# Separate padding values for the source and target arrays of the edge list in a four-layer GNN kernel

A Trainium2 kernel in raw Bass, reviewed for correctness before it was run.

## The reference

~~~python
import numpy as np
import jax
import jax.numpy as jnp
def _softmax(x, axis=-1):
    return jax.nn.softmax(x, axis=axis)
def _gelu(x):
    return jax.nn.gelu(x, approximate=True)
def _silu(x):
    return jax.nn.silu(x)
def _sigmoid(x):
    return jax.nn.sigmoid(x)
def _layernorm(x, axis=-1, eps=1e-05):
    m = jnp.mean(x, axis=axis, keepdims=True)
    v = jnp.var(x, axis=axis, keepdims=True)
    return (x - m) / jnp.sqrt(v + eps)
def _scatter_add(tgt, idx, src, axis=0):
    return tgt.at[idx].add(src)
def _segment_sum(src, seg, n):
    return jax.ops.segment_sum(src, seg, n)
kernel_name = 'mk_gnn_preln_d4_gnn_r8_81ebe8'
def setup_inputs(seed: int=0):
    np.random.seed(seed)
    _w = jnp.asarray
    def _rec_inputs():
        import jax
        import jax.numpy as jnp
        _gk = jax.random.key(seed)
        x = -0.000202 + 1 * jax.random.normal(jax.random.fold_in(_gk, 1), (12500, 64), jnp.float32)
        _s = jax.random.randint(jax.random.fold_in(_gk, 2), (100000,), 0, 12500, jnp.int32)
        _d = jax.random.randint(jax.random.fold_in(_gk, 3), (100000,), 0, 12500, jnp.int32)
        _loop = jnp.arange(12500, dtype=jnp.int32)
        src = jnp.concatenate([_s, _d, _loop])
        dst = jnp.concatenate([_d, _s, _loop])
        _o = jnp.argsort(dst, stable=True)
        src = src[_o]
        dst = dst[_o]
        edge_attr_64 = -5.16925e-05 + 1.00005 * jax.random.normal(jax.random.fold_in(_gk, 13), (212500, 64), jnp.float32)
        edge_weight = jax.random.uniform(jax.random.fold_in(_gk, 15), (212500,), jnp.float32, 0.0, 1)
        return (x, src, dst, edge_attr_64, edge_weight)
    x, src, dst, edge_attr_64, edge_weight = _rec_inputs()
    def _L0_gnn_setup():
        import jax, jax.numpy as jnp
        import numpy as np
        N = 12500
        E = 200000
        IN_F = 64
        OUT_F = 64
        BN_EPS = 1e-05
        def _t_o_inv_perm(n):
            idx = np.arange(n)
            p = idx * 4 % n + idx * 4 // n
            inv = np.empty(n, dtype=np.int64)
            inv[p] = idx
            return (p, inv)
        def make_hamilton(weight):
            r, i, j, k = jnp.split(weight, 4, axis=1)
            hamilton = jnp.concatenate([jnp.concatenate([r, -i, -j, -k], axis=1), jnp.concatenate([i, r, -k, j], axis=1), jnp.concatenate([j, k, r, -i], axis=1), jnp.concatenate([k, -j, i, r], axis=1)], axis=0)
            return hamilton
        key = jax.random.key(seed)
        ks = jax.random.split(key, 5)
        x = jax.random.normal(ks[0], (N, IN_F), dtype=jnp.float32)
        edge_row = jax.random.randint(ks[1], (E,), 0, N, dtype=jnp.int64)
        edge_col = jax.random.randint(ks[2], (E,), 0, N, dtype=jnp.int64)
        edge_val = jax.random.uniform(ks[3], (E,), dtype=jnp.float32)
        stdv = np.sqrt(6.0 / (IN_F // 4 + OUT_F))
        weight = jax.random.uniform(ks[4], (IN_F // 4, OUT_F), minval=-stdv, maxval=stdv, dtype=jnp.float32)
        gamma = jnp.ones((OUT_F,), dtype=jnp.float32)
        beta = jnp.zeros((OUT_F,), dtype=jnp.float32)
        return {'x': x, 'edge_row': edge_row, 'edge_col': edge_col, 'edge_val': edge_val, 'weight': weight, 'gamma': gamma, 'beta': beta}
    _L0_gnn_all = _L0_gnn_setup()
    _L0_gnn_in = {k: v for k, v in _L0_gnn_all.items() if k in ('weight', 'gamma', 'beta')}
    del _L0_gnn_all
    def _L1_gnn_setup():
        import jax, jax.numpy as jnp
        import numpy as np
        N_NODES = 12500
        N_EDGES = 156250
        D_IN = 64
        D_OUT = 64
        key = jax.random.key(seed)
        k1, k2, k3, k4 = jax.random.split(key, 4)
        features = jax.random.normal(k1, (N_NODES, D_IN), dtype=jnp.float32)
        limit = float(np.sqrt(6.0 / (D_IN + D_OUT)))
        weight = jax.random.uniform(k2, (D_IN, D_OUT), minval=-limit, maxval=limit, dtype=jnp.float32)
        bias = jnp.zeros((D_OUT,), dtype=jnp.float32)
        src = jax.random.randint(k3, (N_EDGES,), 0, N_NODES, dtype=jnp.int32)
        dst = jax.random.randint(k4, (N_EDGES,), 0, N_NODES, dtype=jnp.int32)
        return {'features': features, 'weight': weight, 'bias': bias, 'src': src, 'dst': dst, 'n_nodes': N_NODES}
    _L1_gnn_all = _L1_gnn_setup()
    _L1_gnn_in = {k: v for k, v in _L1_gnn_all.items() if k in ('weight', 'bias')}
    del _L1_gnn_all
    def _L2_gnn_setup():
        import jax, jax.numpy as jnp
        import numpy as np
        N_NODES = 12500
        N_EDGES = 200000
        D = 64
        key = jax.random.key(seed)
        ks = jax.random.split(key, 7)
        x = jax.random.normal(ks[0], (N_NODES, D), dtype=jnp.float32)
        edge_index = jax.random.randint(ks[1], (2, N_EDGES), 0, N_NODES, dtype=jnp.int64)
        edge_attr = jax.random.normal(ks[2], (N_EDGES, D), dtype=jnp.float32)
        s = 1.0 / np.sqrt(D)
        W1 = jax.random.normal(ks[3], (D, D), dtype=jnp.float32) * s
        b1 = jnp.zeros((D,), dtype=jnp.float32)
        W2 = jax.random.normal(ks[4], (D, D), dtype=jnp.float32) * s
        b2 = jnp.zeros((D,), dtype=jnp.float32)
        return {'x': x, 'edge_index': edge_index, 'edge_attr': edge_attr, 'W1': W1, 'b1': b1, 'W2': W2, 'b2': b2}
    _L2_gnn_all = _L2_gnn_setup()
    _L2_gnn_in = {k: v for k, v in _L2_gnn_all.items() if k in ('W1', 'b1', 'W2', 'b2')}
    del _L2_gnn_all
    def _L3_gnn_setup():
        import jax, jax.numpy as jnp
        import numpy as np
        EPS = 1e-05
        def _bn(h, g, b):
            m = h.mean(axis=0)
            v = ((h - m) ** 2).mean(axis=0)
            return (h - m) * jax.lax.rsqrt(v + EPS) * g + b
        key = jax.random.key(seed)
        ks = jax.random.split(key, 12)
        N, E, G = (6250, 100000, 16)
        Dn = De = Du = Dout = 64
        x = jax.random.normal(ks[0], (N, Dn), jnp.float32)
        edge_index = jax.random.randint(ks[1], (2, E), 0, N, jnp.int64)
        edge_attr = jax.random.normal(ks[2], (E, De), jnp.float32)
        u = jax.random.normal(ks[3], (G, Du), jnp.float32)
        batch = jnp.sort(jax.random.randint(ks[4], (N,), 0, G, jnp.int64))
        s = lambda k, i, o: jax.random.normal(k, (i, o), jnp.float32) * (1.0 / np.sqrt(i))
        return {'x': x, 'edge_index': edge_index, 'edge_attr': edge_attr, 'u': u, 'batch': batch, 'W1a': s(ks[5], Dn + De, Dout), 'g1a': jnp.ones((Dout,)), 'b1a': jnp.zeros((Dout,)), 'W1b': s(ks[6], Dout, Dout), 'g1b': jnp.ones((Dout,)), 'b1b': jnp.zeros((Dout,)), 'W2a': s(ks[7], Dn + Dout + Du, Dout), 'g2a': jnp.ones((Dout,)), 'b2a': jnp.zeros((Dout,)), 'W2b': s(ks[8], Dout, Dout), 'g2b': jnp.ones((Dout,)), 'b2b': jnp.zeros((Dout,))}
    _L3_gnn_all = _L3_gnn_setup()
    _L3_gnn_in = {k: v for k, v in _L3_gnn_all.items() if k in ('u', 'W1a', 'g1a', 'b1a', 'W1b', 'g1b', 'b1b', 'W2a', 'g2a', 'b2a', 'W2b', 'g2b', 'b2b')}
    del _L3_gnn_all
    return {'x': x, 'src': src, 'dst': dst, 'edge_attr_64': edge_attr_64, 'edge_weight': edge_weight, 'L0_gnn_weight': _L0_gnn_in['weight'], 'L0_gnn_gamma': _L0_gnn_in['gamma'], 'L0_gnn_beta': _L0_gnn_in['beta'], 'L1_gnn_weight': _L1_gnn_in['weight'], 'L1_gnn_bias': _L1_gnn_in['bias'], 'L2_gnn_W1': _L2_gnn_in['W1'], 'L2_gnn_b1': _L2_gnn_in['b1'], 'L2_gnn_W2': _L2_gnn_in['W2'], 'L2_gnn_b2': _L2_gnn_in['b2'], 'L3_gnn_u': _L3_gnn_in['u'], 'L3_gnn_W1a': _L3_gnn_in['W1a'], 'L3_gnn_g1a': _L3_gnn_in['g1a'], 'L3_gnn_b1a': _L3_gnn_in['b1a'], 'L3_gnn_W1b': _L3_gnn_in['W1b'], 'L3_gnn_g1b': _L3_gnn_in['g1b'], 'L3_gnn_b1b': _L3_gnn_in['b1b'], 'L3_gnn_W2a': _L3_gnn_in['W2a'], 'L3_gnn_g2a': _L3_gnn_in['g2a'], 'L3_gnn_b2a': _L3_gnn_in['b2a'], 'L3_gnn_W2b': _L3_gnn_in['W2b'], 'L3_gnn_g2b': _L3_gnn_in['g2b'], 'L3_gnn_b2b': _L3_gnn_in['b2b']}
def reference(x, src, dst, edge_attr_64, edge_weight, L0_gnn_weight, L0_gnn_gamma, L0_gnn_beta, L1_gnn_weight, L1_gnn_bias, L2_gnn_W1, L2_gnn_b1, L2_gnn_W2, L2_gnn_b2, L3_gnn_u, L3_gnn_W1a, L3_gnn_g1a, L3_gnn_b1a, L3_gnn_W1b, L3_gnn_g1b, L3_gnn_b1b, L3_gnn_W2a, L3_gnn_g2a, L3_gnn_b2a, L3_gnn_W2b, L3_gnn_g2b, L3_gnn_b2b):
    import jax
    import jax.numpy as jnp
    def _L0_gnn_ref(x, edge_row, edge_col, edge_val, weight, gamma, beta):
        import jax, jax.numpy as jnp
        import numpy as np
        N = 12500
        E = 200000
        IN_F = 64
        OUT_F = 64
        BN_EPS = 1e-05
        def _t_o_inv_perm(n):
            idx = np.arange(n)
            p = idx * 4 % n + idx * 4 // n
            inv = np.empty(n, dtype=np.int64)
            inv[p] = idx
            return (p, inv)
        def make_hamilton(weight):
            r, i, j, k = jnp.split(weight, 4, axis=1)
            hamilton = jnp.concatenate([jnp.concatenate([r, -i, -j, -k], axis=1), jnp.concatenate([i, r, -k, j], axis=1), jnp.concatenate([j, k, r, -i], axis=1), jnp.concatenate([k, -j, i, r], axis=1)], axis=0)
            return hamilton
        n_in = x.shape[1]
        n_out = weight.shape[1]
        hamilton = make_hamilton(weight)
        _, inv_in = _t_o_inv_perm(n_in)
        _, inv_out = _t_o_inv_perm(n_out)
        hamilton = hamilton[inv_in][:, inv_out]
        support = x @ hamilton
        msg = edge_val[:, None] * support[edge_col]
        out = jax.ops.segment_sum(msg, edge_row, num_segments=x.shape[0])
        mean = jnp.mean(out, axis=0)
        var = jnp.mean((out - mean) ** 2, axis=0)
        y = gamma * (out - mean) * jax.lax.rsqrt(var + BN_EPS) + beta
        return jnp.tanh(y)
    def _L1_gnn_ref(features, weight, bias, src, dst, n_nodes):
        import jax, jax.numpy as jnp
        import numpy as np
        N_NODES = 12500
        N_EDGES = 156250
        D_IN = 64
        D_OUT = 64
        ones_e = jnp.ones(src.shape[0], dtype=features.dtype)
        deg_out = jnp.maximum(jax.ops.segment_sum(ones_e, src, num_segments=n_nodes), 1.0)
        deg_in = jnp.maximum(jax.ops.segment_sum(ones_e, dst, num_segments=n_nodes), 1.0)
        h = features * (deg_out ** (-0.5))[:, None] @ weight
        rst = jax.ops.segment_sum(h[src], dst, num_segments=n_nodes)
        rst = rst * (deg_in ** (-0.5))[:, None] + bias
        return rst
    def _L2_gnn_ref(x, edge_index, edge_attr, W1, b1, W2, b2):
        import jax, jax.numpy as jnp
        import numpy as np
        N_NODES = 12500
        N_EDGES = 200000
        D = 64
        src = edge_index[0]
        dst = edge_index[1]
        msg = jax.nn.relu(x[src] + edge_attr)
        agg = jax.ops.segment_sum(msg, dst, num_segments=x.shape[0])
        h = x + agg
        h = jax.nn.relu(h @ W1 + b1)
        return h @ W2 + b2
    def _L3_gnn_ref(x, edge_index, edge_attr, u, batch, W1a, g1a, b1a, W1b, g1b, b1b, W2a, g2a, b2a, W2b, g2b, b2b):
        import jax, jax.numpy as jnp
        import numpy as np
        EPS = 1e-05
        def _bn(h, g, b):
            m = h.mean(axis=0)
            v = ((h - m) ** 2).mean(axis=0)
            return (h - m) * jax.lax.rsqrt(v + EPS) * g + b
        N = x.shape[0]
        row, col = (edge_index[0], edge_index[1])
        h = jnp.concatenate([x[col], edge_attr], axis=1)
        h = jax.nn.relu(_bn(h @ W1a, g1a, b1a))
        h = _bn(h @ W1b, g1b, b1b)
        seg = jax.ops.segment_sum(h, row, num_segments=N)
        cnt = jax.ops.segment_sum(jnp.ones((h.shape[0],), h.dtype), row, num_segments=N)
        agg = seg / jnp.maximum(cnt, 1.0)[:, None]
        h2 = jnp.concatenate([x, agg, u[batch]], axis=1)
        h2 = jax.nn.relu(_bn(h2 @ W2a, g2a, b2a))
        return _bn(h2 @ W2b, g2b, b2b)
    edge_index = jnp.stack([src, dst])
    batch0 = jnp.zeros((12500,), jnp.int32)
    h = jnp.maximum(_layernorm(x, axis=-1), 0.0)
    x = x + _L0_gnn_ref(h, src, dst, edge_weight, L0_gnn_weight, L0_gnn_gamma, L0_gnn_beta)
    h = jnp.maximum(_layernorm(x, axis=-1), 0.0)
    x = x + _L1_gnn_ref(h, L1_gnn_weight, L1_gnn_bias, src, dst, 12500)
    h = jnp.maximum(_layernorm(x, axis=-1), 0.0)
    x = x + _L2_gnn_ref(h, edge_index, edge_attr_64, L2_gnn_W1, L2_gnn_b1, L2_gnn_W2, L2_gnn_b2)
    h = jnp.maximum(_layernorm(x, axis=-1), 0.0)
    x = x + _L3_gnn_ref(h, edge_index, edge_attr_64, L3_gnn_u, batch0, L3_gnn_W1a, L3_gnn_g1a, L3_gnn_b1a, L3_gnn_W1b, L3_gnn_g1b, L3_gnn_b1b, L3_gnn_W2a, L3_gnn_g2a, L3_gnn_b2a, L3_gnn_W2b, L3_gnn_g2b, L3_gnn_b2b)
    return x
_drawn_inputs = setup_inputs
def setup_inputs(seed=0):
    import zlib
    import numpy as np
    out = dict(_drawn_inputs(seed))
    spreads = {'L0_gnn_gamma': (1.0, 0.6),
     'L0_gnn_beta': (0.0, 0.1),
     'L1_gnn_bias': (0.0, 0.1),
     'L2_gnn_b1': (0.0, 0.8),
     'L2_gnn_b2': (0.0, 0.718),
     'L3_gnn_g1a': (1.0, 0.6),
     'L3_gnn_b1a': (0.0, 0.8),
     'L3_gnn_g1b': (1.0, 0.6),
     'L3_gnn_b1b': (0.0, 0.8),
     'L3_gnn_g2a': (1.0, 0.6),
     'L3_gnn_b2a': (0.0, 0.8),
     'L3_gnn_g2b': (1.0, 0.6),
     'L3_gnn_b2b': (0.0, 0.753)}
    factors = {'L3_gnn_u': 8.0}
    for name, (base, spread) in spreads.items():
        noise = np.random.default_rng([zlib.crc32(name.encode()), seed]).standard_normal(out[name].shape)
        drawn = base * np.exp(spread * noise) if base else spread * noise
        out[name] = jnp.asarray(drawn.astype(out[name].dtype))
    for name, factor in factors.items():
        out[name] = (out[name] * factor).astype(out[name].dtype)
    return out
~~~

## The kernel before

This version passed the check below.

Parts that the change does not touch are left out, as marked.

~~~python
from contextlib import ExitStack
import concourse.bass as bass
from concourse import mybir
F32 = mybir.dt.float32
I32 = mybir.dt.int32
I16 = mybir.dt.int16
ALU = mybir.AluOpType
ACT = mybir.ActivationFunctionType
AX = mybir.AxisListType.X
ENG = mybir.EngineType
P = 128
N = 12500
E = 212500
D = 64
NB = -(-N // P)
NP = NB * P
LAST = N - (NB - 1) * P
NT = -(-E // P)
TC = -(-NT // P)
EP = TC * P * P
PAD_NODE = NP - 1
U = 32
K = -(-(NT + NB - 1) // U) * U
IT = K // U
KC = -(-K // P)
RW = D + 1
REP = 8
ACC_ROWS = NP + P
Q = NB // 2
GP = 7
GROUPS = Q // GP
EPS = 1e-5
CLEARS = 3
CLEAR = ACC_ROWS // P // CLEARS * RW
CLEAR_AT = NB * RW - CLEAR
assert ACC_ROWS // P % CLEARS == 0 and CLEAR_AT >= 2 * NT - 1
SLOTS = 8
RUNS = U // SLOTS
WEIGHTS = ("hamilton", "l1", "l2a", "l2b", "l3_h", "l3_b", "l3_x", "l3_agg", "l3_out")
VECTORS = ("gamma", "beta", "l2_b1", "l2_b2", "l3_u", "g2a", "b2a", "g2b", "b2b", "scale", "shift")
ROWS = ("l1_bias", "g1a", "b1a", "g1b", "b1b")
class Memory:
    pass
SERIAL = []
def new_semaphore(nc, name):
    SERIAL.append(name)
    return nc.alloc_semaphore(name=f"{name}_{len(SERIAL)}")
def sems(nc, *names):
    return {n: new_semaphore(nc, n) for n in names}
def ring(nc, name, n):
    return [new_semaphore(nc, f"{name}{i}_") for i in range(n)]
def node_rows(ap, lo, hi):
    return ap[lo * P:hi * P, :].rearrange("(b p) f -> p b f", p=P)
def allocate(nc, ctx):
    def sb(name, shape, dt=F32):
        return ctx.enter_context(nc.sbuf_tensor(name, shape, dt))
    def dram(name, shape, dt=F32):
        return nc.dram_tensor(name, shape, dt).ap()
    m = Memory()
    m.x = sb("x_nodes", [P, NB, D])
    m.h = sb("h_nodes", [P, NB, RW])
    m.both = sb("pair_nodes", [P, 2 * NB * RW])
    m.pair = m.both[:, 0:NB * 2 * D].rearrange("p (b f) -> p b f", b=NB)
    m.work = sb("work_nodes", [P, NB * RW])
    m.cols = sb("step_cols", [P, 4, K])
    m.src, m.rel, m.wt, m.member = (m.cols[:, i, :] for i in range(4))
    m.gather_idx = sb("gather_idx", [P, K + U], I32)
    m.scatter_idx = sb("scatter_idx", [P, K], I32)
    m.block_of = sb("block_of_step", [1, K], I32)
    m.gram = sb("gram", [D, RW])
    m.turned_gram = sb("turned_gram", [P, RW])
    m.scale_row, m.shift_row = sb("scale_row", [P, 2 * D]), sb("shift_row", [P, 2 * D])
    m.row = {n: sb(f"row_{n}", [P, D]) for n in ROWS}
    m.valid, m.twice, m.u0 = sb("valid", [P, 1]), sb("twice", [P, 1]), sb("u0", [D, 1])
    m.share, m.count = sb("share", [P, 1]), sb("count", [P, 1])
    m.rows = sb("step_rows", [P, 2, SLOTS, 2, P], I16)
    compared = sb("compared", [P, 8, P])
    m.compared = compared[:, :, :].rearrange("p q n -> p (q n)")
    m.onehot, m.same = compared[:, 0:4, :], compared[:, 4:8, :]
    m.together = compared[:, 0:GP, :].rearrange("p q n -> p (q n)")
    m.turned = m.rows[:, :, :, :, :].rearrange("p h s r e -> p (h s r e)").bitcast(F32)[:, 0:GP * P]
    m.slot = [sb(f"slot{i}", [P, RW + 1 + D]) for i in range(SLOTS)]
    m.hidden_in = [m.gather_idx[:, i * SLOTS * D:(i + 1) * SLOTS * D].bitcast(F32) for i in range(2)]
    m.msg = sb("message", [P, 4, 2 * D])
    m.msg_junk = sb("junk", [P, 2, P])
    m.attr_turned = m.rows[:, :, :, :, :].rearrange("p h s r e -> p (h s r e)").bitcast(F32)[0:D, 0:SLOTS * P]
    m.hidden_out = [m.msg[:, :, :].rearrange("p r f -> p (r f)"), m.same.rearrange("p q n -> p (q n)")]
    m.zero = sb("zero", [P, RW])
    m.idx = [sb(f"idx{i}", [P, SLOTS], I32) for i in range(RUNS)]
    m.ident = sb("ident", [P, P])
    m.before = sb("before", [P, P])
    m.ones = sb("ones", [P, P])
    m.fold = sb("fold_halves", [P, P])
    m.iota_row = sb("iota_row", [P, P])
    m.part = sb("partition_no", [P, 1])
    m.trash = sb("trash_row", [P, 1])
    m.dout = sb("degree_out", [P, NB])
    m.din = sb("degree_in", [P, NB])
    m.small = sb("small", [P, 6 * D])
    m.stat = sb("stat", [P, NB])
    m.stat2 = sb("stat2", [P, NB])
    m.w = {n: sb(f"w_{n}", [P, P]) for n in WEIGHTS}
    m.w1a, m.w1a_ea = sb("w1a", [P, D]), sb("w1a_attr", [D, D])
    m.col = {n: sb(f"col_{n}", [P, 1]) for n in VECTORS}
    m.repeats = sb("repeats", [P, U])
    m.psum = [ctx.enter_context(nc.psum_tensor(f"psum{i}", [P, 512], F32)) for i in range(8)]
    m.hidden = dram("attr_products", (K // SLOTS * P, SLOTS * D))
    m.tile_keys = dram("tile_keys", (TC * P,))
    m.step_tile, m.step_block = dram("step_tile", (KC * P,), I32), dram("step_block", (KC * P,), I32)
    m.step_rows = dram("step_row_keys", (KC * P, 2 * P), I16)
    m.table = dram("node_table", (NP, D))
    m.acc = [dram(f"by_source{i}", (ACC_ROWS, RW)) for i in range(REP)]
    return m
def constants_and_nodes(nc, m, a):
    with ExitStack() as ctx:
        s = sems(nc, "iotas", "zeros_ready", "loaded", "blank")
        block = ctx.enter_context(nc.Block())
        @block.gpsimd
        def _(pool):
            g = nc.gpsimd
            g.iota(m.iota_row[:, :], pattern=[[1, P]], base=0, channel_multiplier=0,
                   allow_small_or_imprecise_dtypes=True)
            g.iota(m.part[:, :], pattern=[[0, 1]], base=0, channel_multiplier=1,
                   allow_small_or_imprecise_dtypes=True)
            g.iota(m.trash[:, :], pattern=[[0, 1]], base=NP, channel_multiplier=1,
                   allow_small_or_imprecise_dtypes=True)
            pool.wait_ge(s["blank"], 4)
            g.affine_select(out=m.ident[:, :], in_=m.ident[:, :], compare_op=ALU.not_equal, fill=1.0,
                            base=0, pattern=[[-1, P]], channel_multiplier=1)
            g.affine_select(out=m.before[:, :], in_=m.ones[:, :], compare_op=ALU.is_gt, fill=0.0,
                            base=0, pattern=[[-1, P]], channel_multiplier=1)
            for shift in (-D, 0, D):
                part = g.affine_select(out=m.fold[:, :], in_=m.fold[:, :], compare_op=ALU.not_equal, fill=1.0,
                                       base=shift, pattern=[[-1, P]], channel_multiplier=1)
                part.then_inc(s["iotas"], 1)
                pool.wait_ge(s["iotas"], (shift + D) // D + 1)
        @block.vector
        def _(dve):
            v = nc.vector
            v.memset(m.ident[:, :], 0.0).then_inc(s["blank"], 1)
            v.memset(m.ones[:, :], 1.0).then_inc(s["blank"], 1)
            v.memset(m.fold[:, :], 0.0).then_inc(s["blank"], 1)
            v.memset(m.x[:, NB - 1, :], 0.0).then_inc(s["blank"], 1)
            v.memset(m.work[:, CLEAR_AT:CLEAR_AT + CLEAR], 0.0).then_inc(s["zeros_ready"], 1)
            v.memset(m.h[:, :, D:RW], 1.0)
        @block.sync
        def _(sp):
            sp.dma_start(m.x[:, 0:NB - 1, :], node_rows(a["x"], 0, NB - 1)).then_inc(s["loaded"], 16)
            sp.wait_ge(s["blank"], 4)
            sp.dma_start(m.x[0:LAST, NB - 1, :], a["x"][(NB - 1) * P:N, :]).then_inc(s["loaded"], 16)
            sp.wait_ge(s["zeros_ready"], 1)
            for acc in m.acc:
                rows = acc.rearrange("(p r) f -> p (r f)", p=P)
                for lo in range(0, ACC_ROWS // P * RW, CLEAR):
                    sp.dma_start(rows[:, lo:lo + CLEAR], m.work[:, CLEAR_AT:CLEAR_AT + CLEAR]).then_inc(m.cleared, 16)
            sp.wait_ge(s["loaded"], 32)
def plan_steps(nc, m, a):
    with ExitStack() as ctx:
        s = sems(nc, "numbers", "keys_in", "key", "keys_out", "keys_wide", "counted", "tiles_known", "plan_out",
                 "fetched", "as_rows", "rows_out", "turned", "evacuated", "clear")
        sb = lambda name, shape, dt=F32: ctx.enter_context(nc.sbuf_tensor(name, shape, dt))
        keys = sb("keys", [P, TC, 1], I32)
        keyf = sb("keyf", [P, TC])
        tile_no = sb("tile_no", [P, TC])
        step_no = sb("step_no", [P, KC])
        tile_of = sb("tile_of", [P, KC])
        blk_of = sb("blk_of", [P, KC])
        tile_i = sb("tile_i", [P, KC], I32)
        blk_i = sb("blk_i", [P, KC], I32)
        wide = m.work[:, 0:NT - 1]
        junk = m.work[:, NT:2 * NT - 1]
        pair = m.both
        got = [pair[:, i * KC * P:(i + 1) * KC * P].rearrange("p (c e) -> p c e", c=KC) for i in range(3)]
        got_i = [got[0].bitcast(I32), got[1].bitcast(I32)]
        hh = m.h[:, :, :].rearrange("p b f -> p (b f)")
        rel = pair[:, 3 * KC * P:4 * KC * P].rearrange("p (c e) -> p c e", c=KC)
        srcf = hh[:, 0:KC * P].rearrange("p (c e) -> p c e", c=KC)
        memb = hh[:, KC * P:2 * KC * P].rearrange("p (c e) -> p c e", c=KC)
        tmp = hh[:, 2 * KC * P:3 * KC * P].rearrange("p (c e) -> p c e", c=KC)
        rows16 = m.work[:, 0:KC * P].bitcast(I16).rearrange("p (c r e) -> p c r e", c=KC, r=2)
        block = ctx.enter_context(nc.Block())
        @block.gpsimd
        def _(pool):
            g = nc.gpsimd
            g.iota(tile_no[:, :], pattern=[[P, TC]], base=0, channel_multiplier=1,
                   allow_small_or_imprecise_dtypes=True).then_inc(s["numbers"], 1)
            g.iota(step_no[:, :], pattern=[[P, KC]], base=0, channel_multiplier=1,
                   allow_small_or_imprecise_dtypes=True).then_inc(s["numbers"], 1)
            pool.wait_ge(s["tiles_known"], 1)
            for c in range(KC):
                for to, table in ((got_i[0], a["src"]), (got_i[1], a["dst"]), (got[2], a["edge_weight"])):
                    g.indirect_dma_start(to[:, c, :], None, table,
                                         bass.IndirectOffsetOnAxis(ap=tile_i[:, c:c + 1], axis=0)).then_inc(s["fetched"], 16)
        @block.sync
        def _(sp):
            sp.dma_start(keys[:, :, :], a["dst"].rearrange("(c p) e -> p c e", p=P)[:, :, P - 1:P],
                         allow_slow_non_contiguous=True).then_inc(s["keys_in"], 16)
            sp.wait_ge(s["key"], 3)
            sp.dma_start(m.tile_keys.rearrange("(c p) -> p c", p=P), keyf[:, :],
                         allow_slow_non_contiguous=True).then_inc(s["keys_out"], 16)
            sp.wait_ge(s["keys_out"], 16)
            sp.dma_start(wide, m.tile_keys[0:NT - 1].partition_broadcast(P)).then_inc(s["keys_wide"], 16)
            sp.wait_ge(s["tiles_known"], 2)
            for to, frm in ((m.step_tile, tile_i), (m.step_block, blk_i)):
                sp.dma_start(to.rearrange("(c p) -> p c", p=P), frm[:, :],
                             allow_slow_non_contiguous=True).then_inc(s["plan_out"], 16)
            sp.wait_ge(s["plan_out"], 32)
            sp.dma_start(m.block_of[:, :], m.step_block[0:K].rearrange("(a k) -> a k", a=1)).then_inc(s["plan_out"], 16)
            sp.wait_ge(s["as_rows"], 3)
            sp.dma_start(m.step_rows.rearrange("(c p) e -> p c e", p=P),
                         rows16.rearrange("p c r e -> p c (r e)")).then_inc(s["rows_out"], 16)
            sp.wait_ge(s["rows_out"], 16)
            sp.wait_ge(s["plan_out"], 48)
            sp.wait_ge(m.cleared, 16 * CLEARS * REP)
        @block.vector
        def _(dve):
            v = nc.vector
            dve.wait_ge(s["keys_in"], 16)
            v.tensor_scalar(keys[:, :, 0], keys[:, :, 0], 7, None, ALU.arith_shift_right).then_inc(s["key"], 1)
            dve.wait_ge(s["key"], 1)
            v.tensor_copy(keyf[:, :], keys[:, :, 0]).then_inc(s["key"], 1)
# ... lines 222 to 258 left out
            dve.wait_ge(s["evacuated"], KC)
            v.tensor_copy(m.gather_idx[:, 0:K], m.src).then_inc(s["evacuated"], 1)
        @block.tensor
        def _(pe):
# ... lines 263 to 299 left out
BANKS = ((0, 4), (4, GP))
# ... lines 301 to 372 left out
def steps_by_source(nc, m, last_layer):
    with ExitStack() as ctx:
# ... lines 375 to 380 left out
        H = SLOTS
        R = 4
        B = 4
        SB = 2 if last_layer else 4
        GRAM = 6
# ... lines 386 to 402 left out
        def _(dve):
# ... lines 404 to 408 left out
            with dve.Fori(0, IT) as i:
                def compare(j):
# ... lines 411 to 414 left out
                    rel_row, src_row = m.rows[:, run % 2, n, 0, :], m.rows[:, run % 2, n, 1, :]
                    src_col = m.src[:, bass.ds(k, 1)]
                    dve.wait_ge(s["z"], ahead(k - R, R))
                    v.tensor_scalar(m.onehot[:, j % R, :], rel_row, m.part[:, :], None, ALU.is_equal).then_inc(s["onehot"], 1)
# ... lines 419 to 425 left out
                def aim(run):
# ... lines 427 to 433 left out
                    f = i * (4 * RUNS) + run * 4
                    rep, src = m.repeats[:, run * H:run * H + H], m.src[:, bass.ds(k, H)]
                    to_trash = m.small[:, 0:H]
                    dve.wait_ge(s["idx"], i * RUNS + run + 1)
                    v.tensor_scalar(rep, rep, 0.0, None, ALU.is_gt).then_inc(s["fix"], 1)
                    v.tensor_scalar(to_trash, src, -1.0, m.trash[:, :], ALU.mult, ALU.add).then_inc(s["fix"], 1)
                    dve.wait_ge(s["fix"], f + 2)
                    v.tensor_tensor(to_trash, to_trash, rep, ALU.mult).then_inc(s["fix"], 1)
                    dve.wait_ge(s["fix"], f + 3)
                    v.tensor_tensor(at, to_trash, src, ALU.add).then_inc(s["fix"], 1)
                    dve.wait_ge(s["staged"], ahead(k - U + 2 * H - 1, U))
                    v.tensor_tensor(m.idx[run][:, :], to_trash, src, ALU.add).then_inc(s["idx"], 1)
                def scale(j):
                    if j % H == 0:
# ... lines 448 to 559 left out
def steps_by_target(nc, m, inputs, with_attr):
    with ExitStack() as ctx:
# ... lines 562 to 567 left out
        H, R, GRAM, HIDDEN = SLOTS, 4, 4, 4
# ... lines 569 to 804 left out
def columns_of(nc, m, terms, to, func=ACT.Copy, bias=None):
    T = len(terms)
# ... lines 807 to 1028 left out
    link(v.tensor_tensor(tmp, mu, mu, ALU.mult))
    link(v.tensor_scalar(var, square, 1.0 / count, None, ALU.mult))
    link(v.tensor_tensor(var, var, tmp, ALU.subtract))
    link(v.tensor_scalar(var, var, 0.0, EPS, ALU.max, ALU.add))
    return n, mu, var, tmp, link
def rows_of_norm(nc, dve, s, m, gamma, beta, mu, var, tmp, link):
    v = nc.vector
    link(v.reciprocal(tmp, m.small[:, 3 * D:4 * D]))
    link(v.tensor_tensor(m.scale_row[:, 0:D], tmp, gamma[:, :], ALU.mult))
    link(v.tensor_copy(m.scale_row[:, D:P], m.scale_row[:, 0:D]))
    link(v.tensor_tensor(tmp, mu, m.scale_row[:, 0:D], ALU.mult))
    link(v.tensor_tensor(m.shift_row[:, 0:D], beta[:, :], tmp, ALU.subtract))
    link(v.tensor_copy(m.shift_row[:, D:P], m.shift_row[:, 0:D]))
def norm_of_edge_input(nc, m):
    with ExitStack() as ctx:
        s = sems(nc, "step", "ready", "brought", "group", "sums", "kept", "turned", "scaled", "formed",
                 "squares", "products", "rooted")
        block = ctx.enter_context(nc.Block())
        left = m.pair[:, :, 0:D]
        group = m.compared[:, 0:2 * GP * RW]
        sums = m.work[0:RW, 0:P]
        wide_sum = m.work[:, P:2 * P]
        prod, prod_ea = m.work[0:D, 2 * P:2 * P + D], m.work[0:D, 2 * P + D:3 * P]
        @block.vector
        def _(dve):
            v = nc.vector
            v.memset(m.h[:, :, D:RW], 1.0).then_inc(s["ready"], 1)
            dve.wait_ge(s["ready"], 2)
            v.tensor_scalar(m.h[:, NB - 1, :], m.h[:, NB - 1, :], m.valid[:, :], None, ALU.mult).then_inc(s["ready"], 1)
            dve.wait_ge(s["ready"], 3)
            v.tensor_tensor(left, m.h[:, :, 0:D], m.din[:, :].unsqueeze(2).to_broadcast([P, NB, D]),
                            ALU.mult).then_inc(s["ready"], 1)
            dve.wait_ge(s["sums"], 1)
            v.tensor_copy(sums, m.psum[0][0:RW, 0:P]).then_inc(s["kept"], 1)
            dve.wait_ge(s["turned"], 1)
            v.tensor_scalar(m.turned_gram[:, 0:D], m.psum[1][:, 0:D], m.twice[:, :], None, ALU.mult).then_inc(s["scaled"], 1)
            v.tensor_copy(m.turned_gram[:, D:RW], m.psum[1][:, D:RW]).then_inc(s["scaled"], 1)
            dve.wait_ge(s["scaled"], 2)
            v.tensor_scalar(wide_sum, m.ones[:, :], m.turned_gram[:, D:RW], None, ALU.mult).then_inc(s["scaled"], 1)
            dve.wait_ge(s["formed"], 1)
            v.tensor_tensor(prod, m.psum[2][0:D, 0:D], m.w1a[0:D, :], ALU.mult).then_inc(s["squares"], 1)
            dve.wait_ge(s["formed"], 2)
            v.tensor_tensor(prod_ea, m.psum[3][0:D, 0:D], m.w1a_ea[:, :], ALU.mult).then_inc(s["squares"], 1)
            dve.wait_ge(s["products"], 2)
            n, mu, var, tmp, link = norm_rows(nc, dve, m, s, 0, m.psum[4][:, 0:D], m.psum[5][:, 0:D], E)
            dve.wait_ge(s["rooted"], 1)
            rows_of_norm(nc, dve, s, m, m.row["g1a"], m.row["b1a"], mu, var, tmp, link)
            v.tensor_tensor(m.w["l3_h"][:, :], m.w["l3_h"][:, :], m.scale_row[:, :], ALU.mult)
        @block.gpsimd
        def _(pool):
            nc.gpsimd.affine_select(out=m.valid[:, :], in_=m.valid[:, :], compare_op=ALU.is_gt, fill=0.0,
                                    base=LAST, pattern=[[0, 1]], channel_multiplier=-1).then_inc(s["ready"], 1)
            pool.wait_ge(s["ready"], 4)
            pool.sem_inc(s["group"], 1)
            with pool.Fori(0, GROUPS) as g:
                pool.wait_ge(s["group"], g + 1)
                settle(pool)
                nc.gpsimd.tensor_copy(group.rearrange("p (b f) -> p b f", f=RW), group_of(m.h, g, width=RW)).then_inc(s["brought"], 1)
        @block.tensor
        def _(pe):
            nc.tensor.matmul(m.psum[0][0:RW, 0:P], m.zero[:, 0:RW], m.ones[:, :], start=True, stop=False,
                             skip_group_check=True)
            pe.wait_ge(s["ready"], 4)
            with pe.Fori(0, GROUPS) as g:
                pe.wait_ge(s["brought"], g + 1)
                for b in range(2 * GP):
                    last = nc.tensor.matmul(m.psum[0][0:RW, 0:P], group[:, b * RW:(b + 1) * RW],
                                            m.both[:, bass.ds(g * (2 * GP * 2 * D) + b * 2 * D, 2 * D)],
                                            start=False, stop=False, skip_group_check=True)
                last.then_inc(s["group"], 1)
            nc.tensor.matmul(m.psum[0][0:RW, 0:P], m.zero[:, 0:RW], m.ones[:, :], start=False, stop=True,
                             skip_group_check=True).then_inc(s["sums"], 1)
            pe.wait_ge(s["kept"], 1)
            nc.tensor.transpose(m.psum[1][:, 0:RW], sums, m.ident[0:RW, 0:RW]).then_inc(s["turned"], 1)
            pe.wait_ge(s["scaled"], 3)
            nc.tensor.matmul(m.psum[2][0:D, 0:D], m.turned_gram[:, 0:D], m.w1a[:, :], start=True, stop=True).then_inc(s["formed"], 1)
            nc.tensor.matmul(m.psum[3][0:D, 0:D], m.gram[:, 0:D], m.w1a_ea[:, :], start=True, stop=True).then_inc(s["formed"], 1)
            nc.tensor.matmul(m.psum[4][:, 0:D], wide_sum, m.w1a[:, :], start=True, stop=True).then_inc(s["products"], 1)
            pe.wait_ge(s["squares"], 2)
            nc.tensor.matmul(m.psum[5][:, 0:D], m.ones[0:D, :], prod, start=True, stop=False)
            nc.tensor.matmul(m.psum[5][:, 0:D], m.ones[0:D, :], prod_ea, start=False, stop=True).then_inc(s["products"], 1)
        @block.scalar
        def _(act):
            act.wait_ge(s["step"], 5)
            nc.scalar.activation(m.small[:, 3 * D:4 * D], m.small[:, D:2 * D], ACT.Sqrt).then_inc(s["rooted"], 1)
def norm_of_edge_output(nc, m):
    with ExitStack() as ctx:
        s = sems(nc, "step", "widened", "formed", "squares", "products", "rooted", "mean")
        block = ctx.enter_context(nc.Block())
        w = m.w["l3_b"]
        wide_sum, prod = m.work[0:D, 0:P], m.work[0:D, P:P + D]
        @block.vector
        def _(dve):
            v = nc.vector
            v.tensor_scalar(wide_sum, m.ones[0:D, :], m.gram[:, D:RW], None, ALU.mult).then_inc(s["widened"], 1)
            dve.wait_ge(s["formed"], 1)
            v.tensor_tensor(prod, m.psum[0][0:D, 0:D], w[0:D, 0:D], ALU.mult).then_inc(s["squares"], 1)
            dve.wait_ge(s["products"], 2)
            n, mu, var, tmp, link = norm_rows(nc, dve, m, s, 0, m.psum[1][:, 0:D], m.psum[2][:, 0:D], E)
            dve.wait_ge(s["rooted"], 1)
            rows_of_norm(nc, dve, s, m, m.row["g1b"], m.row["b1b"], mu, var, tmp, link)
            v.tensor_tensor(w[:, :], w[:, :], m.scale_row[:, :], ALU.mult)
            v.tensor_scalar(m.stat[:, :], m.dout[:, :], 1.0, None, ALU.max).then_inc(s["mean"], 1)
            dve.wait_ge(s["mean"], 1)
            v.reciprocal(m.stat2[:, :], m.stat[:, :]).then_inc(s["mean"], 1)
            dve.wait_ge(s["mean"], 2)
            sums = m.both[:, 0:NB * RW].rearrange("p (b f) -> p b f", f=RW)[:, :, 0:D]
            v.tensor_tensor(sums, sums, m.stat2[:, :].unsqueeze(2).to_broadcast([P, NB, D]), ALU.mult)
            v.tensor_scalar(m.din[:, :], m.dout[:, :], 1.0, None, ALU.min)
        @block.tensor
        def _(pe):
            nc.tensor.matmul(m.psum[0][0:D, 0:D], m.gram[:, 0:D], w[0:D, 0:D], start=True, stop=True).then_inc(s["formed"], 1)
            pe.wait_ge(s["widened"], 1)
            nc.tensor.matmul(m.psum[1][:, 0:D], wide_sum, w[0:D, 0:D], start=True, stop=True).then_inc(s["products"], 1)
            pe.wait_ge(s["squares"], 1)
            nc.tensor.matmul(m.psum[2][:, 0:D], m.ones[0:D, :], prod, start=True, stop=True).then_inc(s["products"], 1)
        @block.scalar
        def _(act):
            act.wait_ge(s["step"], 5)
            nc.scalar.activation(m.small[:, 3 * D:4 * D], m.small[:, D:2 * D], ACT.Sqrt).then_inc(s["rooted"], 1)
def keep_degree_out(nc, m):
    with ExitStack() as ctx:
        block = ctx.enter_context(nc.Block())
        @block.vector
        def _(dve):
            sums = m.both[:, 0:NB * RW].rearrange("p (b f) -> p b f", f=RW)
            nc.vector.tensor_copy(m.dout[:, :].unsqueeze(2), sums[:, :, D:RW])
def store(nc, m, out):
    with ExitStack() as ctx:
        s = sems(nc, "stored")
        block = ctx.enter_context(nc.Block())
        @block.sync
        def _(sp):
            sp.dma_start(node_rows(out, 0, NB - 1), m.x[:, 0:NB - 1, :]).then_inc(s["stored"], 16)
            sp.dma_start(out[(NB - 1) * P:N, :], m.x[0:LAST, NB - 1, :]).then_inc(s["stored"], 16)
            sp.wait_ge(s["stored"], 32)
def gnn_stack(nc, a, out):
    with ExitStack() as ctx:
        m = allocate(nc, ctx)
        first = m.both[:, 0:NB * RW].rearrange("p (b f) -> p b f", f=RW)
        second = m.both[:, NB * RW:NB * RW + NB * D].rearrange("p (b f) -> p b f", f=D)
        work = m.work[:, 0:NB * D]
        columns_in_h = m.h[:, :, :].rearrange("p b f -> p (b f)")[:, 0:NB * D]
        with nc.cleanup_on_exit():
            m.cleared = nc.alloc_semaphore(name="cleared")
            constants_and_nodes(nc, m, a)
            load_parameters(nc, m, a)
            plan_steps(nc, m, a)
            layer_norm(nc, m)
            node_product(nc, m, [m.h], m.w["hamilton"], put_rows(nc, m.pair))
            steps_by_source(nc, m, last_layer=False)
            sum_copies(nc, m)
            keep_degree_out(nc, m)
            columns_of(nc, m, [([first], None)], work)
            batch_norm(nc, m, work, m.col["gamma"], m.col["beta"], ACT.Tanh)
            add_columns(nc, m, work)
        with nc.cleanup_on_exit():
            layer_norm(nc, m)
            scale_by_degree_out(nc, m)
            node_product(nc, m, [m.h], m.w["l1"], put_rows(nc, work.rearrange("p (b f) -> p b f", f=D)))
            keep_table(nc, m, work.rearrange("p (b f) -> p b f", f=D))
            steps_by_target(nc, m, a, with_attr=False)
            finish_second_layer(nc, m)
        with nc.cleanup_on_exit():
            layer_norm(nc, m)
            keep_table(nc, m, m.h[:, :, 0:D])
            steps_by_target(nc, m, a, with_attr=True)
            columns_of(nc, m, [([m.h, m.pair], m.w["l2a"])], work, ACT.Relu, m.col["l2_b1"])
            product_of_columns(nc, m, work, m.w["l2b"], columns_in_h, m.col["l2_b2"])
            add_columns(nc, m, columns_in_h)
        with nc.cleanup_on_exit():
            layer_norm(nc, m)
            norm_of_edge_input(nc, m)
            node_product(nc, m, [m.h], m.w["l3_h"], put_rows(nc, m.pair), row=m.shift_row)
            steps_by_source(nc, m, last_layer=True)
            sum_copies(nc, m)
            norm_of_edge_output(nc, m)
            has_edge = lambda g, lo, hi: m.din[:, bass.ds(g * (2 * GP) + 2 * lo, 2 * (hi - lo))].unsqueeze(2)\
                .to_broadcast([P, 2 * (hi - lo), D])
            node_product(nc, m, [first], m.w["l3_b"],
                         lambda g, lo, hi, rows: nc.vector.tensor_tensor(group_of(second, g, lo, hi), rows, has_edge(g, lo, hi),
                                                                         ALU.mult), row=m.shift_row)
            columns_of(nc, m, [([m.h], m.w["l3_x"]), ([second], m.w["l3_agg"])], work, ACT.Identity, m.col["l3_u"])
            batch_norm(nc, m, work, m.col["g2a"], m.col["b2a"], ACT.Relu)
            product_of_columns(nc, m, work, m.w["l3_out"], columns_in_h)
            batch_norm(nc, m, columns_in_h, m.col["g2b"], m.col["b2b"], ACT.Identity)
            add_columns(nc, m, columns_in_h)
            store(nc, m, out)
_SHAPE = (N, D)
def kernel(**inputs):
    import numpy as np
    import concourse.bacc as bacc
    from concourse.bass_utils import run_bass_kernel_spmd
    nc = bacc.Bacc("TRN2", target_bir_lowering=False, num_devices=1)
    arrays = {}
    given = {}
    def give(name, array):
        array = np.ascontiguousarray(array)
        arrays[f"in_{name}"] = array
        given[name] = nc.dram_tensor(f"in_{name}", array.shape, mybir.dt.from_np(array.dtype), kind="ExternalInput").ap()
    for name, fill in (("src", PAD_NODE), ("dst", PAD_NODE), ("edge_weight", 0)):
        give(name, np.pad(np.asarray(inputs[name]), (0, EP - E), constant_values=fill).reshape(TC * P, P))
    attr = np.pad(np.asarray(inputs["edge_attr_64"]), ((0, NT * P - E), (0, 0)))
    give("edge_attr", attr)
    give("attr_turned", attr.reshape(NT, P, D).transpose(0, 2, 1).reshape(NT * D, P))
    names = {"x": "x",
             "gamma": "L0_gnn_gamma", "beta": "L0_gnn_beta", "l1_w": "L1_gnn_weight", "l1_bias": "L1_gnn_bias",
             "l2_w1": "L2_gnn_W1", "l2_b1": "L2_gnn_b1", "l2_w2": "L2_gnn_W2", "l2_b2": "L2_gnn_b2", "u": "L3_gnn_u",
             "w1a": "L3_gnn_W1a", "g1a": "L3_gnn_g1a", "b1a": "L3_gnn_b1a", "w1b": "L3_gnn_W1b", "g1b": "L3_gnn_g1b",
             "b1b": "L3_gnn_b1b", "w2a": "L3_gnn_W2a", "g2a": "L3_gnn_g2a", "b2a": "L3_gnn_b2a", "w2b": "L3_gnn_W2b",
             "g2b": "L3_gnn_g2b", "b2b": "L3_gnn_b2b"}
    for name, theirs in names.items():
        give(name, inputs[theirs])
    part = np.array([[0, 1, 2, 3], [1, 0, 3, 2], [2, 3, 0, 1], [3, 2, 1, 0]])
    sign = np.array([[1, -1, -1, -1], [1, 1, -1, 1], [1, 1, 1, -1], [1, -1, 1, 1]], np.float32)
    n = np.arange(D)
    place = np.empty(D, np.int64)
    place[n * 4 % D + n * 4 // D] = n
    row, col = np.meshgrid(place, place, indexing="ij")
    quarter = D // 4
    weight = np.asarray(inputs["L0_gnn_weight"])
    give("hamilton", weight[row % quarter, part[row // quarter, col // quarter] * quarter + col % quarter])
    give("signs", sign[row // quarter, col // quarter])
    out = nc.dram_tensor("out_0", _SHAPE, F32, kind="ExternalOutput").ap()
    gnn_stack(nc, given, out)
    r = run_bass_kernel_spmd(nc, [arrays], core_ids=[0])
    return r.results[0]["out_0"]
~~~

## The change

The edge list is padded from 212500 to 212992 entries so that it divides into whole groups of 128 tiles of 128. Until now every padded edge named node `NP - 1` as both source and target, a row of the last block. The change keeps the source at `NP - 1`, a legal row of the node table, and moves the target to `NP`, one past the last node row. No block of real nodes then claims a padded edge in its one-hot rows, degrees or edge statistics.

~~~diff
--- before.py
+++ after.py
@@ -17,9 +17,10 @@
 LAST = N - (NB - 1) * P
 NT = -(-E // P)
 TC = -(-NT // P)
 EP = TC * P * P
-PAD_NODE = NP - 1
+PAD_SOURCE = NP - 1
+PAD_TARGET = NP
 U = 32
 K = -(-(NT + NB - 1) // U) * U
 IT = K // U
 KC = -(-K // P)
@@ -1225,9 +1226,9 @@
     def give(name, array):
         array = np.ascontiguousarray(array)
         arrays[f"in_{name}"] = array
         given[name] = nc.dram_tensor(f"in_{name}", array.shape, mybir.dt.from_np(array.dtype), kind="ExternalInput").ap()
-    for name, fill in (("src", PAD_NODE), ("dst", PAD_NODE), ("edge_weight", 0)):
+    for name, fill in (("src", PAD_SOURCE), ("dst", PAD_TARGET), ("edge_weight", 0)):
         give(name, np.pad(np.asarray(inputs[name]), (0, EP - E), constant_values=fill).reshape(TC * P, P))
     attr = np.pad(np.asarray(inputs["edge_attr_64"]), ((0, NT * P - E), (0, 0)))
     give("edge_attr", attr)
     give("attr_turned", attr.reshape(NT, P, D).transpose(0, 2, 1).reshape(NT * D, P))
~~~

## The check

The check is the build for the chip, then a run in the instruction-level simulator with its race detector on. The run must end, and the outputs must be finite and agree with the reference within bounds. The ways it can end:

A. it passes
B. a data race: two accesses to the same memory (SBUF, PSUM or DRAM) that nothing orders, a PSUM bank conflict among them
C. a semaphore race: a wait that different increments can meet, or an increment or clear that is not ordered with a wait and can change what the wait sees
D. deadlock or hang: instructions wait on each other for ever, whether the build finds the cycle, the simulator stops, or the run times out
E. NaN or inf turns up in an output or on the way
F. wrong values: finite, but they differ from the reference by more than the check allows
G. a read of memory that was never written or still holds another tile's data, or an access out of bounds
H. the build refuses the kernel: no space, an operand or instruction that the hardware rules do not allow, or a check of the builder such as low-precision accumulation
I. the chip stops the program with an error

## The review, before the run

**Sizes.** NB = 98, NP = 12544, LAST = 84, NT = 1661, TC = 13 and EP = 212992. Tile 1660 holds 20 real edges and 108 padded ones. `K` rounds NT + NB - 1 = 1758 up to 1760, so steps 1758 and 1759 are spare.

**Index bounds: safe.** The source fill stays 12543. It feeds `gather_idx` and the scatter rows, and the table has 12544 rows, so no source-driven indirect access moves. The visible code turns the target only into tile keys and relative rows. Its largest value, 12544, is exact in fp32 and fits the I16 row keys.

**Plan of steps: unchanged.** `wide` loads `m.tile_keys[0:NT - 1]`, the keys of tiles 0 to 1659, all of them real edges. Keys of tiles 1660 to 1663 rise by one but are not loaded. The count of tiles passed therefore still saturates at 1660.

**Semaphores, slots, PSUM banks: unchanged.** The diff alters only host data and constant names. No instruction, wait, increment or buffer differs, so a new deadlock or ordering race is very unlikely. If a left-out line still names `PAD_NODE`, the build stops; no visible line does.

**Last real step, k = 1757 (tile 1660, block 97).** The padded relative row was 12543 - 12416 = 127. It is now 128, which equals no entry of `m.part` or `iota_row`. The padded edges leave this step as intended.

**Zero degrees: safe.** Pad node 12543 loses its 108 padded edges. Pad nodes 12500 to 12542 already had degree zero in the passing version, so the normalisation already copes with that.

**Spare steps: the least trusted place.** The tile saturates at 1660, so the natural block number is k - 1660, which is 98 and then 99.

- Before, padded rows at k = 1758 had relative row 12543 - 98·128 = -1, and the real rows were lower still. The step matched nothing.
- Now the padded rows give 12544 - 12544 = 0. All 108 match one-hot row 0 of step 1758.
- Step 1759 gives -128 and stays empty, if relative rows use the unclamped block.

**Where step 1758 lands.** The plan's arithmetic is left out, so this part is inferred. `m.pair` has 98 blocks, and block 99 would end at column 12800 of `m.both`, which has 12740. The block used for addressing is therefore probably clamped to 97.

The relative row cannot use that clamped block without another mask. The 20 real edges of tile 1660 would otherwise be processed three times, and the earlier version passed. The likely pairing is an unclamped relative row with a clamped address, so row 0 of step 1758 is node 12416, a real node.

**Effect in `steps_by_source`.** Messages go to source 12543, a discarded row, and the first layer's weights are zero. The last layer's Gram sums may gain 108 rows out of 212500, comparable to the contamination that already passed.

**Effect in `steps_by_target`.** Node 12416 would gain 108 copies of table row 12543 and 108 in its in-degree, against roughly 17 real edges. The second layer would scale that row by about 125^-0.5 instead of 17^-0.5. The third layer would add 108 spurious ReLU messages. The values stay finite, but one output row would be far off and later statistics slightly off.

**What would save it.** A mask on k < 1758, or a discarded destination block 98, would make the change harmless. No visible line shows either. The passing version needed neither, because its spare steps were empty by arithmetic.

**NaN or unwritten reads.** If block 98 were used unclamped, columns 12544 onward of `m.both` would matter. The earlier version would already have read them, because a zero one-hot row still multiplies them.

Chances: A 0.31, B 0.01, C 0.01, D 0.01, E 0.02, F 0.58, G 0.03, H 0.03, I 0.00.

Forecast: F.

## The result

The version gave wrong values.

~~~text
output 0 (12500, 64): relative error 5.284e-02 (under 2e-2 is asked for); farthest at (12416, 29): -126.83984375 for -5.0864033699035645
~~~

## The repair

A later version passed the same check. Against the failing version:

~~~diff
--- before.py
+++ after.py
@@ -13,23 +13,23 @@
 E = 212500
 D = 64
 NB = -(-N // P)
 NP = NB * P
 LAST = N - (NB - 1) * P
 NT = -(-E // P)
 TC = -(-NT // P)
 EP = TC * P * P
 PAD_SOURCE = NP - 1
-PAD_TARGET = NP
 U = 32
 K = -(-(NT + NB - 1) // U) * U
 IT = K // U
 KC = -(-K // P)
+PAD_TARGET = (K - NT + 1) * P
 RW = D + 1
 REP = 8
 ACC_ROWS = NP + P
 Q = NB // 2
 GP = 7
 GROUPS = Q // GP
 EPS = 1e-5
 CLEARS = 3
 CLEAR = ACC_ROWS // P // CLEARS * RW
~~~

## Which parts matter

Each of these was run through the same check:

- only the part of the repair at lines 27 to 27 (from `RW = D + 1`) of the failing version: passed the check

## Why

**The fault.** The fault is `PAD_TARGET = NP`. NP is one past the last node row, but the step plan walks more blocks than there are node blocks. `K = -(-(NT + NB - 1) // U) * U` rounds 1661 + 98 - 1 = 1758 steps up to 1760.

**The arithmetic.** The load `m.tile_keys[0:NT - 1]` takes the keys of tiles 0 to 1659, so the tile number of a step stops rising at 1660. From there each further step raises the block by one. Step 1757 is tile 1660 with block 97, step 1758 is tile 1660 with block 98, and step 1759 is tile 1660 with block 99. Tile 1660 holds 20 real edges and 108 padded ones. The relative row of a padded edge is its target minus block × 128:

- Target 12543 (the passing version): 127, -1, -129. Only step 1757 matches, in row 127, which is the discarded row 12543.
- Target 12544 (the failing version): 128, 0, -128. Step 1758 matches in row 0.
- Target 12800 (the repair): 384, 256, 128. Nothing matches.

In the failing version all 108 padded edges therefore match one-hot row 0 of step 1758. Block 98 holds no nodes. The tool's farthest element is at row 12416, which is 97·128, the first row of block 97. This agrees with the spare step's result being added at block 97, as an address clamped to the last block would do. Node 12416 then receives 108 false edges on top of its real ones. That explains a finite but far too large value, -126.84 for -5.09, and a relative error of 5.284e-02 against the limit of 2e-2.

**The repair.** The line `PAD_TARGET = (K - NT + 1) * P` gives (1760 - 1661 + 1)·128 = 12800. The largest block any step can name on the last tile is (K - 1) - (NT - 1) = K - NT = 99, whose rows end at 12799. A target one block beyond that has a relative row of at least 128 in every step. The value still fits I16 and is exact in fp32.

The line cures the fault and does not merely silence the check. The padded edges drop out of every step, and the formula follows K and NT if the sizes change.

The run of parts agrees. Adding only that line passed, with the earlier `PAD_TARGET = NP` still in place, because the later assignment replaces it. Removing the earlier line changes nothing in the program. The new line stands after `KC` because it needs K, and its distance from `U` has no other meaning.

**Not settled.** The lines that plan the steps, form the relative rows and limit the block are left out, so the tile and block of each step are worked out from the visible sizes, and the clamp to block 97 is inferred from the failing row. No run shows how much of the error each layer adds, nor whether row 12416 alone exceeds the limit or shifted statistics in the last layer also contribute.

## On a chip

Yes. The false edges come from the padded values and the step arithmetic, not from timing or from a checker's rule, so a chip would give node 12416 the same wrong sums, with nothing in the change to raise an error. This rests on the code and the simulator's result; no chip run is shown.

## The review in hindsight

The forecast was right in letter, cause and row. The deciding step was evaluating the new target in the rounding steps as well as in the last real step: "Now the padded rows give 12544 - 12544 = 0", where the old target gave -1.

The second useful step took the earlier pass as evidence. If the relative row used a clamped block, the 20 real edges would be counted three times, so the relative row had to be unclamped and only the address clamped. That led to node 12416, the row the tool names.

The 0.31 left on a pass fits the mask or discarded block in the left-out lines that the review named as what would save the change. Nothing in the result contradicts its main steps. It could have added that a target beyond block 99, the last block a step can name, would match no step.

## What to carry to other kernels

When a padding value is chosen so that nothing matches it, test it against every step the loops run, including the steps added by rounding the count up, and not only against the real data's range. Here a value one past the last node row was outside every real block and yet inside the first spare one. Derive the value from the loop's own extent, as `(K - NT + 1) * P` does, and check that nothing uses it as an index and that its dtype holds it. An earlier value may have been harmless only by arithmetic, so work out its result in the spare steps before replacing it.
